# A change to a kernel

A Trainium2 kernel in raw Bass. Each change is traced through the code before it is run; then its result is given, and at the end why.

## The inputs

The reference program's inputs, by name, type and shape:

~~~text
x: float32 [64, 32, 512]
itok_B_0_15: int32 [64]
itok_B_0_31: int32 [64]
itok_Bx16_0_63: int32 [64, 16]
itok_B_207_1644: int32 [64]
L0_cond_weights: float32 [16, 32, 32]
L1_cond_weight: float32 [16, 512, 512]
L2_cond_weights: float32 [32, 32, 32]
L2_cond_biases: float32 [32, 1, 32]
L3_cond_Wq: float32 [4096, 512]
L3_cond_Wk: float32 [1024, 512]
L3_cond_Wv: float32 [1024, 512]
L3_cond_Wo: float32 [512, 4096]
L3_cond_q_norm_w: float32 [128]
L3_cond_k_norm_w: float32 [128]
L3_cond_k_cache: float32 [64, 32, 8, 128]
L3_cond_v_cache: float32 [64, 32, 8, 128]
~~~

## The kernel

This version passes the check below. Parts that the changes do not touch are left out, as marked.

~~~python
from contextlib import ExitStack
import numpy as np
import concourse.bass as bass
import concourse.mybir as mybir
ALU = mybir.AluOpType
ACT = mybir.ActivationFunctionType
F32 = mybir.dt.float32
F32R = mybir.dt.float32r
I32 = mybir.dt.int32
P = 128
B, S, HID = 64, 32, 512
ROWS = B * S
GB = P // S
G = B // GB
IC = HID // P
CONDS, SUBJ = 16, 32
D, HQ, HK = 128, 32, 8
REP = HQ // HK
PAGES, PSIZE, NPP = 64, 32, 16
# ... lines 20 to 22 left out
KVD = HK * D
RC = ROWS // 512
CB = B // RC
WV_EARLY = 1 + REP
THETA, EPS = 10000.0, 1e-6
SCALE = 1.0 / float(np.sqrt(D))
# ... lines 29 to 33 left out
def rope_frequencies():
    exponent = np.arange(0, D, 2, dtype=np.float32) / np.float32(D)
    f = (1.0 / THETA ** exponent.astype(np.float64)).astype(np.float32)
    return np.concatenate([f, f]).reshape(P, 1)
class Alloc:
    def __init__(self, nc, ctx, stage):
        self.nc, self.ctx, self.stage = nc, ctx, stage
    def sb(self, name, shape, dt=F32):
        return self.ctx.enter_context(self.nc.sbuf_tensor(f"{self.stage}_{name}", shape, dt))
    def ps(self, name, cols=512):
        return self.ctx.enter_context(self.nc.psum_tensor(f"{self.stage}_{name}", [P, cols], F32))
    def sem(self, name, n=None):
        if n is None:
            return self.ctx.enter_context(self.nc.semaphore(f"{self.stage}_{name}"))
        return [self.ctx.enter_context(self.nc.semaphore(f"{self.stage}_{name}{i}")) for i in range(n)]
def f32(ap):
    return ap.bitcast(F32)
def stage_prep(nc, weight1, cond, subj, w0, w2, bias2, ident, adapters, tables):
    cond_sb, subj_sb, w0_all, w2_all, bias_rows = tables
    R = 4
    with ExitStack() as ctx:
        a_ = Alloc(nc, ctx, "prep")
        natural = [a_.sb(f"natural{r}", [P, IC, HID]) for r in range(R)]
        turned = [a_.ps(f"turned{c}") for c in range(IC)]
        ident_steps = a_.sem("ident_steps")
        loaded = a_.sem("loaded", R)
        tables_loaded = a_.sem("tables_loaded")
        transposed = a_.sem("transposed")
        evacuated = a_.sem("evacuated", IC)
        block = ctx.enter_context(nc.Block())
        def load(sp, r, a):
            sp.dma_start(natural[r][:], weight1[bass.ds(a, 1)].rearrange(
                "a (oc p) i -> p (a oc) i", p=P)).then_inc(loaded[r], 16)
        @block.sync
        def _(sp):
            for r in range(R):
                load(sp, r, r)
            with sp.Fori(0, CONDS // R - 1) as i:
                for r in range(R):
                    sp.wait_ge(transposed, (i * R + (r + 1)) * IC)
# ... lines 74 to 82 left out
        def _(pool):
            nc.gpsimd.memset(ident[:], 0.0).then_inc(ident_steps, 1)
            pool.wait_ge(ident_steps, 1)
            nc.gpsimd.affine_select(out=ident[:], in_=ident[:], compare_op=ALU.not_equal, fill=1.0,
                                    base=0, pattern=[[-1, P]], channel_multiplier=1).then_inc(ident_steps, 1)
        @block.tensor
        def _(pe):
            pe.wait_ge(ident_steps, 2)
            def adapters_of(i, first):
                for r in range(R):
                    pe.wait_ge(loaded[r], i * 16 + 16)
                    for c in range(IC):
                        if r or not first:
                            pe.wait_ge(evacuated[c], i * R + r)
                        for oc in range(IC):
                            last = nc.tensor.transpose(turned[c][:, oc * P:(oc + 1) * P],
                                                       natural[r][:, oc, c * P:(c + 1) * P], ident[:])
# ... lines 100 to 104 left out
        def _(dve):
            with dve.Fori(0, CONDS) as a:
                for c in (0, 2):
                    dve.wait_ge(transposed, a * IC + (c + 1))
                    nc.vector.tensor_copy(adapters[:, bass.ds(a * IC + c, 1), :].rearrange("p a o -> p (a o)"),
                                          turned[c][:]).then_inc(evacuated[c], 1)
        @block.scalar
        def _(act):
            with act.Fori(0, CONDS) as a:
                for c in (1, 3):
                    act.wait_ge(transposed, a * IC + (c + 1))
# ... lines 116 to 122 stand in the diff
        a_ = Alloc(nc, ctx, "maps")
        cond_sb, subj_sb, w0_all, w2_all, bias_rows = tables
        bias_all = a_.sb("bias_all", [P, SUBJ])
        diag0 = [a_.sb(f"diag0_{u}", [P, P]) for u in range(2)]
        diag2 = [a_.sb(f"diag2_{u}", [P, P]) for u in range(2)]
        bias = [a_.sb(f"bias{u}", [P, 1]) for u in range(2)]
        slots = a_.sb("slots", [P, GB, IC, HID])
        xin = [a_.sb(f"xin{u}", [P, HID]) for u in range(2)]
        x12 = [a_.sb(f"x12_{u}", [P, HID]) for u in range(2)]
        x1t = [a_.sb(f"x1t{u}", [P, IC, P]) for u in range(2)]
        x3 = [a_.sb(f"x3_{u}", [P, HID]) for u in range(2)]
        x3t = [a_.sb(f"x3t{u}", [P, IC, P]) for u in range(2)]
        l0_ps, l1_ps, l2_ps = (a_.ps(f"l{n}") for n in range(3))
        x1t_ps = a_.ps("x1t_bank")
        x3t_ps = a_.ps("x3t_bank")
        bias_ps = a_.ps("bias_turned")
# ... lines 139 to 156 left out
        wv_loaded = a_.sem("wv_loaded")
# ... lines 158 to 169 left out
        def _(sp):
            for u in range(2):
                sp.dma_start(xin[u][:], x_rows[u * P:(u + 1) * P]).then_inc(xin_loaded[u], 16)
            load_wv(sp, wv, w_nat, slice(0, WV_EARLY), wv_loaded)
            sp.wait_ge(wv_loaded, 16)
            def store_x3(i, u):
                g = i * 2 + u
                sp.wait_ge(wv_loaded, 16)
                sp.wait_ge(x3_ready, g + 1)
                sp.dma_start(x3_dram[bass.ds(g * P, P)], x3[u % 2][:]).then_inc(x3_stored[u % 2], 16)
                sp.wait_ge(wv_loaded, 16)
                sp.wait_ge(x3t_ready, g + 1)
                sp.dma_start(x3t_dram[:, :, bass.ds(g * P, P)], x3t[u % 2][:]).then_inc(x3_stored[u % 2], 16)
            def step(i, u, first, last, last_pair=False):
                g = i * 2 + u
                if not last_pair:
                    sp.wait_ge(wv_loaded, 16)
                    sp.wait_ge(x1_ready, g + 1)
                    sp.dma_start(xin[u][:], x_rows[bass.ds((g + 2) * P, P)]).then_inc(xin_loaded[u], 16)
# ... lines 189 to 201 left out
        def _(pool):
# ... lines 203 to 206 left out
            def diagonals(i, u, first):
                g = i * 2 + u
                _, ids = nc.values_load_multi_w_load_instructions(
                    cond_sb[0:1, bass.ds(g * GB, GB)], engines=(mybir.EngineType.Pool,), min_val=0, max_val=CONDS - 1)
                _, subs = nc.values_load_multi_w_load_instructions(
                    subj_sb[0:1, bass.ds(g * GB, GB)], engines=(mybir.EngineType.Pool,), min_val=0, max_val=SUBJ - 1)
                if not first:
                    pool.wait_ge(l0_done, g - 1)
                for q in range(GB):
                    rows = slice(q * S, (q + 1) * S)
                    last = nc.gpsimd.tensor_copy(diag0[u][rows, q * S:(q + 1) * S],
                                                 w0_all[rows, bass.ds(ids[q], 1), :].rearrange("p n d -> p (n d)"))
# ... lines 219 to 221 left out
                for q in range(GB):
                    rows = slice(q * S, (q + 1) * S)
                    nc.gpsimd.tensor_copy(diag2[u][rows, q * S:(q + 1) * S],
                                          w2_all[rows, bass.ds(subs[q], 1), :].rearrange("p n d -> p (n d)"))
                    last = nc.gpsimd.tensor_copy(bias[u][rows, :], bias_all[rows, bass.ds(subs[q], 1)])
# ... lines 227 to 232 left out
        def adapters_of(etype, g, qs):
            _, ids = nc.values_load_multi_w_load_instructions(
                cond_sb[0:1, bass.ds(g * GB + qs[0], len(qs))], engines=(etype,), min_val=0, max_val=CONDS - 1)
            return zip(ids, qs)
        def fill_slots(copy, done, ids, half):
            for a, q in ids:
                copy(slots[:, q, half * HALF:(half + 1) * HALF].rearrange("p c o -> p (c o)"),
                     adapters[:, bass.ds(a * IC + half * HALF, HALF), :].rearrange("p c o -> p (c o)")).then_inc(done, 1)
# ... lines 241 to 279 left out
        def _(act):
            def copy(out, in_):
                return nc.scalar.activation(out, in_, ACT.Copy)
# ... lines 283 to 309 left out
        def _(pe):
            nc.tensor.transpose(bias_ps[:, 0:SUBJ], bias_rows.rearrange("n q d -> n (q d)"),
                                ident[0:SUBJ, 0:SUBJ]).then_inc(bias_steps, 1)
            pe.wait_ge(bias_steps, 2)
            def turn(bank, rows, done):
                for c in range(IC):
                    last = nc.tensor.transpose(bank[:, c * P:(c + 1) * P], rows[:, c * P:(c + 1) * P], ident[:])
# ... lines 317 to 323 left out
            def layer1(g, u, half):
                for filled in (slots_by_dve, slots_by_act):
                    pe.wait_ge(filled, g * 4 + (half * 2 + 2))
                for c in range(half * HALF, (half + 1) * HALF):
                    for q in range(GB):
                        last = nc.tensor.matmul(l1_ps[q * S:(q + 1) * S, :], x1t[u][:, c, q * S:(q + 1) * S],
                                                slots[:, q, c, :], start=(c == 0), stop=(c == IC - 1))
# ... lines 331 to 358 left out
            turn_x1(0, 0)
            groups(pe, step)
            turn_x3(G // 2, -1)
def stage_values(nc, wv, wq, wk, table, seqlens, freq, qw, kw, ident, x3t_hi, x3t_lo, rope, w_nat, stat, v_index,
# ... lines 363 to 369 stand in the diff
        wvt_hi = a_.sb("wvt_hi", [P, IC, KVD], F32R)
        wvt_lo = a_.sb("wvt_lo", [P, IC, KVD], F32R)
        slot_hi = [a_.sb(f"slot_hi{u}", [P, IC, P], F32R) for u in range(U)]
        slot_lo = [a_.sb(f"slot_lo{u}", [P, IC, P], F32R) for u in range(U)]
        v_out = [a_.sb(f"v_out{u}", [P, GB, HK // GB, D]) for u in range(U)]
# ... lines 375 to 377 left out
        seq_f = a_.sb("seq_f", [P, B])
        step_i = a_.sb("step_i", [P, S], I32)
        step_f = a_.sb("step_f", [P, S])
        turns, angle, cosine, sine = (rope[:, n, :] for n in range(4))
# ... lines 382 to 388 stand in the diff
        x3t_loaded = a_.sem("x3t_loaded", RC)
        x3t_hi_ready = a_.sem("x3t_hi_ready")
# ... lines 391 to 397 stand in the diff
        v_ready = a_.sem("v_ready", U)
        v_stored = a_.sem("v_stored", U)
        iotas = a_.sem("iotas")
        chain = a_.sem("chain")
# ... lines 402 to 407 stand in the diff
            split_rows(0)
            for h in range(WV_EARLY, HK):
                split_weights(h)
            for rc in range(1, RC):
                split_rows(rc)
        @block.sync
        def _(sp):
            for rc in range(RC):
                rows = slice(rc * 512, (rc + 1) * 512)
                sp.dma_start(f32(x3t_lo[:, :, rows]), x3t_dram[:, :, rows]).then_inc(x3t_loaded[rc], 16)
                if rc == 0:
                    load_wv(sp, wv, wv_nat, slice(WV_EARLY, HK), wv_loaded)
            sp.dma_start(seq_i[:], seqlens.rearrange("(o b) -> o b", o=1).to_broadcast([P, B])).then_inc(small_loaded, 16)
            sp.dma_start(pages_i[:], table.rearrange("(o b) n -> o b n", o=1).to_broadcast([P, B, NPP])).then_inc(small_loaded, 16)
            sp.dma_start(freq_sb[:], freq).then_inc(small_loaded, 16)
            sp.dma_start(wcol[:, 0:1], qw.rearrange("(p o) -> p o", o=1)).then_inc(small_loaded, 16)
            sp.dma_start(wcol[:, 1:2], kw.rearrange("(p o) -> p o", o=1)).then_inc(small_loaded, 16)
            for half in (slice(0, 64), slice(64, P)):
# ... lines 426 to 432 stand in the diff
                    sp.wait_ge(v_ready[u], (i + 1) * 2)
                    for b in range(GB):
                        sp.dma_start(vn_dram[bass.ds((i * U + u) * GB + b, 1)].rearrange("b q s h d -> s (b q) (h d)"),
                                     v_out[u][b * S:(b + 1) * S].rearrange("s q h d -> s q (h d)")).then_inc(v_stored[u], 16)
# ... lines 437 to 440 left out
        def _(pool):
# ... lines 442 to 447 left out
            def chunk(rc, first):
                pool.wait_ge(x3t_lo_ready, rc + 1)
                for gg in range(GC):
# ... lines 451 to 453 left out
                    for part, x in ((slot_hi, x3t_hi), (slot_lo, x3t_lo)):
                        nc.gpsimd.tensor_copy(part[u][:], f32(x[:, :, bass.ds((rc * GC + gg) * P, P)])).then_inc(slot_ready[u], 1)
            chunk(0, True)
            with pool.Fori(1, RC) as rc:
# ... lines 458 to 472 stand in the diff
                    u, before = gg % U, rc * (GC // U) + gg // U
                    pe.wait_ge(slot_ready[u], before * 2 + 2)
                    if gg >= U or not first:
                        pe.wait_ge(v_ready[u], before * 2)
                    for n in range(2):
                        for c in range(IC):
                            for k, (x, w) in enumerate(((slot_hi, wvt_hi), (slot_hi, wvt_lo), (slot_lo, wvt_hi))):
                                last = nc.tensor.matmul(v_ps[2 * u + n][:], x[u][:, c, :], w[:, c, n * 512:(n + 1) * 512],
                                                        start=(c == 0 and k == 0), stop=(c == IC - 1 and k == 2))
                    last.then_inc(v_done[u], 1)
            chunk(0, True)
            with pe.Fori(1, RC) as rc:
                chunk(rc, False)
# ... lines 486 to 493 stand in the diff
                act.wait_ge(x3t_loaded[rc], 16)
                nc.scalar.activation(x3t_hi[:, :, rows], f32(x3t_lo[:, :, rows]), ACT.Copy).then_inc(x3t_hi_ready, 1)
            split_all(split_weights, split_rows)
            def chunk(rc, first):
                for gg in range(GC):
# ... lines 499 to 502 left out
                    for n in range(2):
                        nc.scalar.activation(v_out[u][:, :, n, :], v_ps[2 * u + n].rearrange("p (q d) -> p q d", q=GB),
                                             ACT.Copy).then_inc(v_ready[u], 1)
# ... lines 506 to 509 left out
            nc.scalar.activation(cosine, turns, ACT.Sin).then_inc(sines, 1)
            with act.Fori(2, RC) as rc:
                chunk(rc, False)
        @block.vector
        def _(dve):
# ... lines 515 to 521 stand in the diff
                dve.wait_ge(x3t_hi_ready, rc + 1)
                nc.vector.tensor_tensor(x3t_lo[:, :, rows], f32(x3t_lo[:, :, rows]), f32(x3t_hi[:, :, rows]),
                                        ALU.subtract).then_inc(x3t_lo_ready, 1)
            split_all(split_weights, split_rows)
            dve.wait_ge(small_loaded, 16 * 9)
# ... lines 527 to 552 left out
            for c in range(PPT):
                rows = slice(c * PSIZE, (c + 1) * PSIZE)
                then(nc_v.tensor_scalar(v_index[rows, :, :], pages_i[rows, :, :].rearrange("p b (t c) -> p b t c", c=PPT)[:, :, :, c],
                                        float(PSIZE), row_f[rows, 0:1], ALU.mult, ALU.add))
            then(nc_v.tensor_copy(stat[:, :, HK], seq_f[:]))
            dve.wait_ge(sines, 2)
# ... lines 559 to 572 stand in the diff
        raw = [a_.sb(f"raw{n}", [P, 512]) for n in range(2)]
        q_squares = [[a_.sb(f"q_squares{v}{r}", [P, 512]) for r in range(REP)] for v in range(2)]
        k_squares = a_.sb("k_squares", [P, 512])
        by_cos = [a_.sb(f"by_cos{n}", [P, 512]) for n in range(2)]
        by_sin = [a_.sb(f"by_sin{n}", [P, 512]) for n in range(2)]
        q_out = [a_.sb(f"q_out{n}", [P, CB, REP, S]) for n in range(2)]
# ... lines 579 to 590 stand in the diff
        proj_done = a_.sem("proj_done")
        raw_ready = a_.sem("raw_ready")
        swapped = a_.sem("swapped")
        squared = a_.sem("squared")
        ksum_done = a_.sem("ksum_done")
# ... lines 596 to 607 left out
        def heads(engine, head):
# ... lines 609 to 612 left out
                    head(i * 2 + u, u, False, False)
            for u in range(2):
                head(HK - 2 + u, u, False, u == 1)
        @block.sync
# ... lines 617 to 624 stand in the diff
                    sp.dma_start(qt_dram[bass.ds(h, 1), :, rc * CB:(rc + 1) * CB, :].rearrange("h d b n -> d (h b n)"),
                                 q_out[rc % 2].rearrange("d b r s -> d (b r s)")).then_inc(q_stored[rc % 2], 16)
                    sp.wait_ge(k_scaled, h * RC + (rc + 1))
                    sp.dma_start(kn_dram[rc * CB:(rc + 1) * CB, :, bass.ds(h, 1), :].rearrange("b d h s -> d b (h s)"),
                                 k_out[rc % 2][:]).then_inc(k_stored[rc % 2], 16)
            heads(sp, head)
            for n in range(2):
                sp.wait_ge(q_stored[n], 16 * HK * (RC // 2))
# ... lines 633 to 647 stand in the diff
                pe.wait_ge(k_mean, chunk)
                nc.tensor.matmul(ksum_ps[:], ones[:], k_squares[:], start=True, stop=True).then_inc(ksum_done, 1)
            def sum_q(h, rc):
                chunk = h * RC + rc
                pe.wait_ge(squared, (chunk + 1) * M)
                pe.wait_ge(stat_turned, chunk)
                for r in range(REP):
# ... lines 655 to 657 left out
            def head(h, u, first, last_head):
                for t in range(TPH):
                    rc, m = divmod(t, M)
                    if rc == 0:
                        pe.wait_ge(w_ready, h * M + (m + 1))
                    if t >= RING or not first:
                        pe.wait_ge(squared, h * TPH + (t - RING + 1))
                    for c in range(IC):
                        for k, (w, x) in enumerate(((w_hi, x3t_hi), (w_hi, x3t_lo), (w_lo, x3t_hi))):
                            last = nc.tensor.matmul(proj_ps[t % RING][:], w[u][:, m, c, :], x[:, c, rc * 512:(rc + 1) * 512],
                                                    start=(c == 0 and k == 0), stop=(c == IC - 1 and k == 2))
                    last.then_inc(proj_done, 1)
                    if m == 2:
# ... lines 671 to 688 stand in the diff
                    rc, m = divmod(t, M)
                    act.wait_ge(proj_done, h * TPH + (t + 1))
                    if t >= 2 or not first:
                        act.wait_ge(products, h * TPH + (t - 1))
                    product = proj_ps[t % RING]
                    chunk = h * RC + rc
                    nc.scalar.activation(raw[t % 2][:], product[:], ACT.Copy).then_inc(raw_ready, 1)
                    if t >= 2 or not first:
                        act.wait_ge(rotated, h * TPH + (t - 1))
                    nc.scalar.activation(by_sin[t % 2][0:64], product[64:P], ACT.Copy)
                    nc.scalar.activation(by_sin[t % 2][64:P], product[0:64], ACT.Copy).then_inc(swapped, 1)
# ... lines 700 to 706 left out
                        nc.scalar.activation(q_squares[rc % 2][m - 1][:], product[:], ACT.Square).then_inc(squared, 1)
                    if rc == 1 and not last:
                        split_weights(h + 1, 1 - u, m)
                    if m == 3:
# ... lines 711 to 717 stand in the diff
        @block.vector
# ... lines 719 to 725 stand in the diff
                cols = slice(rc * 512, (rc + 1) * 512)
                cos, sin = (2, 3) if m == 0 else (0, 1)
                n = t % 2
                dve.wait_ge(raw_ready, h * TPH + (t + 1))
                if t >= 2 or not first:
                    dve.wait_ge(rotated, h * TPH + (t - 1))
                nc.vector.tensor_tensor(by_cos[n][:], raw[n][:], rope[:, cos, cols], ALU.mult)
                dve.wait_ge(swapped, h * TPH + (t + 1))
                nc.vector.tensor_tensor(by_sin[n][:], by_sin[n][:], rope[:, sin, cols], ALU.mult).then_inc(products, 1)
            def mean_k(h, rc, first):
# ... lines 736 to 738 left out
                nc.vector.tensor_scalar(k_rms[:], ksum_ps[:], 1.0 / D, EPS, ALU.mult, ALU.add).then_inc(k_mean, 1)
            def scale_k(h, rc):
# ... lines 741 to 743 left out
                dve.wait_ge(rotated, h * TPH + (rc * M + 1))
                kf = k_out[rc % 2].rearrange("d b s -> d (b s)")
                nc.vector.tensor_tensor(kf, kf, k_rms[:], ALU.mult).then_inc(k_scaled, 1)
            def keep_q(h, rc, first):
# ... lines 748 to 753 left out
                nc.vector.tensor_copy(stat[:, c * CB:(c + 1) * CB, bass.ds(h if rc >= 0 else h - 1, 1)],
                                      stat_t[:, :, 0:1]).then_inc(stat_ready, 1)
            def head(h, u, first, last):
                for t in range(TPH):
                    rc, m = divmod(t, M)
# ... lines 759 to 763 left out
                    if rc == 1 and not last:
                        split_weights(h + 1, 1 - u, m)
                    if m == 4:
                        scale_k(h, rc)
            for m in range(M):
                split_weights(0, 0, m)
            heads(dve, head)
# ... lines 771 to 773 left out
            nc.vector.tensor_scalar(qs, qs, 1.0 / D, EPS, ALU.mult, ALU.add).then_inc(k_mean, 1)
# ... lines 775 to 777 left out
        def _(pool):
            def head(h, u, first, last):
                for t in range(TPH):
                    rc, m = divmod(t, M)
# ... lines 782 to 794 left out
            heads(pool, head)
def stage_attention(nc, table, v_cache, ident, stat, v_index, kt, kn_dram, qt_dram, vn_dram, ot_dram):
    N = 2 * HK
    GH = 4
    RING = 8
# ... lines 800 to 811 left out
    with ExitStack() as ctx:
        a_ = Alloc(nc, ctx, "att")
# ... lines 814 to 821 left out
        new_values = [a_.sb(f"new_values{v}", [P, HK // GH, D]) for v in range(2)]
# ... lines 823 to 827 left out
        probs = a_.sb("probs", [P, RING, KEYS])
        low = [a_.sb(f"low{k}", [P, 1]) for k in range(RING)]
        total = [a_.sb(f"total{k}", [P, 1]) for k in range(RING)]
        inverse = a_.sb("inverse", [P, RING])
# ... lines 832 to 835 left out
        score_ps = a_.ps("score", 2 * BANK)
        turn_ps = a_.ps("turn")
        new_ps = a_.ps("new")
        o_ps = a_.ps("o", GH * BANK)
# ... lines 840 to 856 left out
        turned = a_.sem("turned")
# ... lines 858 to 867 left out
        def _(sp):
            sp.dma_start(pages_sb[:], table.rearrange("(o b) n -> o (b n)", o=1)).then_inc(pages_loaded, 16)
            sp.wait_ge(pages_ready, 1)
            def load_keys(v, b, i, first):
                _, pages = nc.values_load_multi_w_load_instructions(
                    pages_sb[0:1, bass.ds(b * NPP, NPP)], engines=(mybir.EngineType.SP,), min_val=0, max_val=PAGES - 1,
# ... lines 874 to 877 left out
                for n in range(NPP):
                    sp.dma_start(keys_raw[v][:, n], kt[bass.ds(pages[n], 1)].rearrange("n d h k -> d (n h) k")).then_inc(keys_loaded[v], 16)
                sp.dma_start(keys_raw[v][:, NPP], kn_dram[bass.ds(b, 1)].rearrange("b d h s -> d (b h) s")).then_inc(keys_loaded[v], 16)
                sp.dma_start(queries_raw[v][:], qt_dram[:, :, bass.ds(b, 1), :].rearrange("h d b n -> d h (b n)")).then_inc(keys_loaded[v], 16)
            def load_new_values(v, b, done, first):
# ... lines 883 to 885 left out
                sp.dma_start(new_values[v].rearrange("p h d -> p (h d)"),
                             vn_dram[bass.ds(b, 1)].rearrange("b q s h d -> (b q s) (h d)")).then_inc(new_loaded[v], 16)
            def store(v, i):
                sp.wait_ge(pages_loaded, 16)
                sp.wait_ge(o_ready, i * (N // GH) + (v + 1) * (HK // GH))
                sp.dma_start(ot_dram[bass.ds(i * 2 + v, 1)].rearrange("b d h n -> d (b h n)"),
# ... lines 892 to 914 left out
        def _(pool):
            nc.gpsimd.iota(key_no_i[:], pattern=[[1, L]], base=0, channel_multiplier=0).then_inc(iota_done, 1)
            v_rows = v_cache.rearrange("n k h d -> (n k) (h d)")
            def load(v, b, t):
                if t == 0:
                    nc.gpsimd.tensor_copy(v_rows_of[v][:], v_index[:, bass.ds(b, 1), :].rearrange("p b t -> p (b t)")).then_inc(index_ready, 1)
# ... lines 921 to 923 left out
                nc.gpsimd.indirect_dma_start(
                    values[v][:, t, :], None, v_rows,
                    bass.IndirectOffsetOnAxis(ap=v_rows_of[v][:, t:t + 1], axis=0)).then_inc(v_loaded[v], 16)
            def pair(i, first, last_pair):
                for n in range(N):
# ... lines 929 to 934 left out
                    k = n % RING
                    nc.gpsimd.tensor_tensor(probs[:, k, 0:L], probs[:, k, 0:L], inverse[:, k:k + 1].to_broadcast([P, L]),
                                            ALU.mult).then_inc(probs_ready, 1)
                    if n % GH == GH - 1:
                        heads = slice(k - GH + 1, k + 1)
                        nc.gpsimd.tensor_tensor(new_group[n // GH % 2][:], probs[:, heads, L:KEYS],
                                                inverse[:, heads].unsqueeze(2).to_broadcast([P, GH, S]), ALU.mult).then_inc(group_ready, 1)
# ... lines 942 to 948 left out
        def _(pe):
            def scores(i, n):
# ... lines 951 to 956 left out
                for pages, cols in ((slice(0, FIRST), slice(LEFT, 512)), (slice(FIRST, NPP + 1), slice(512, LEFT + KEYS))):
                    if h < NATIVE:
                        last = nc.tensor.matmul(score_ps[:, cols], queries_raw[j][:, h, :], keys_raw[j][:, pages, h, :],
# ... lines 960 to 962 left out
                    for k, (q, kt_) in enumerate(((queries_hi, keys_hi), (queries_hi, keys_lo), (queries_lo, keys_hi))):
                        last = nc.tensor.matmul(score_ps[:, cols], q[j][:, s, :], kt_[j][:, pages, s, :],
                                                start=(k == 0), stop=(k == 2))
                last.then_inc(scores_done, 1)
            def turn(i, n):
# ... lines 968 to 971 left out
                for t in range(PPT):
                    last = nc.tensor.transpose(turn_ps[:, t * P:(t + 1) * P], probs[:, m % RING, t * P:(t + 1) * P], ident[:])
                last.then_inc(turned, 1)
                if m % GH == GH - 1:
                    g = m // GH
                    pe.wait_ge(group_ready, back * (N // GH) + (g + 1))
                    nc.tensor.transpose(new_ps[:, 0:P], new_group[g % 2].rearrange("p h s -> p (h s)"), ident[:]).then_inc(new_turned, 1)
            def weigh(i, n):
# ... lines 980 to 988 left out
                for t in range(PPT):
                    last = nc.tensor.matmul(o, values[j][:, t, h * D:(h + 1) * D], probs_t[m % 2][:, t * P:(t + 1) * P],
                                            start=(t == 0), stop=False, skip_group_check=True)
                last.then_inc(weighed[m % 2], 1)
                if h % GH == GH - 1:
# ... lines 994 to 996 left out
                    for r in range(GH):
                        rows = slice(r * S, (r + 1) * S)
                        nc.tensor.matmul(o_ps[:, r * BANK:r * BANK + P], new_values[j][rows, h // GH, :], new_probs_t[g % 2][rows, :],
# ... lines 1000 to 1016 left out
        def _(act):
            def split(b, i, c, v):
                if c == 0:
                    act.wait_ge(keys_loaded[v], i * KLD + KLD)
                if c < NP:
                    nc.scalar.activation(keys_hi[v][:, PARTS[c]], keys_raw[v][:, PARTS[c], NATIVE:HK], ACT.Copy).then_inc(hi_ready, 1)
                else:
                    nc.scalar.activation(queries_hi[v][:], queries_raw[v][:, NATIVE:HK], ACT.Copy).then_inc(hi_ready, 1)
            def softmax(i, n):
                act.wait_ge(scores_masked, i * N + (n + 1))
                k = n % RING
                nc.scalar.activation(probs[:, k, :], probs[:, k, :], ACT.Exp, bias=low[k][:, 0:1], scale=-1.0,
                                     accum_out=total[k][:, 0:1]).then_inc(exp_done, 1)
            def new_part(i, n, first=False):
# ... lines 1031 to 1036 left out
                nc.scalar.activation(new_probs_t[g % 2][:], new_ps[:, 0:P], ACT.Copy).then_inc(new_kept, 1)
            def keep_o(i, n):
# ... lines 1039 to 1044 left out
                nc.scalar.activation(heads_out[j][:, (g % 2) * GH:(g % 2 + 1) * GH],
                                     o_ps.rearrange("d (h k) -> d h k", h=GH)[:, :, 0:P], ACT.Copy).then_inc(o_ready, 1)
# ... lines 1047 to 1069 left out
        def _(dve):
# ... lines 1071 to 1078 left out
            def columns(b, v):
                cols = stat[:, bass.ds(b, 1), :].rearrange("p b c -> p (b c)")
                nc.vector.reciprocal(batch_cols[v][:, 0:HK], cols[:, 0:HK])
                nc.vector.tensor_copy(batch_cols[v][:, HK:HK + 1], cols[:, HK:HK + 1]).then_inc(cols_ready, 1)
                dve.wait_ge(cols_ready, b + 1)
                nc.vector.tensor_scalar(mask[v][:, 0:L], key_no[:], batch_cols[v][:, HK:HK + 1], MASKED, ALU.is_ge, ALU.mult).then_inc(mask_ready, 1)
            def mask_scores(i, n, first):
                j, h = divmod(n, HK)
                k = n % RING
                if h == 0:
                    dve.wait_ge(mask_ready, i * 2 + (j + 1))
                if n % GH == 0 and (n >= RING or not first):
# ... lines 1091 to 1097 left out
            def main_part(i, n):
                m = n % N
                back = i if n >= 0 else i - 1
                dve.wait_ge(turned, i * N + (n + 1))
                dve.wait_ge(weighed[m % 2], back * (N // 2) + m // 2)
                nc.vector.tensor_copy(probs_t[m % 2][:], turn_ps[:]).then_inc(kept, 1)
            def invert(i, n):
                dve.wait_ge(exp_done, i * N + (n + 1))
                nc.vector.reciprocal(inverse[:, n % RING:n % RING + 1], total[n % RING][:]).then_inc(inverse_ready, 1)
# ... lines 1107 to 1134 left out
            pair(PAIRS - 1, False, True)
            main_part(PAIRS, -2)
            main_part(PAIRS, -1)
def stage_output(nc, wo, ident, ot_dram, x3_dram, out):
    STEPS = RC * HK
# ... lines 1140 to 1156 stand in the diff
        o_hi_ready = a_.sem("o_hi_ready")
        o_lo_ready = a_.sem("o_lo_ready")
        step_done = a_.sem("step_done")
        product_done = a_.sem("product_done")
        x3_loaded = a_.sem("x3_loaded", 2)
        y_ready = a_.sem("y_ready")
        y_stored = a_.sem("y_stored", 2)
        block = ctx.enter_context(nc.Block())
# ... lines 1165 to 1172 stand in the diff
            def load_x3(rc, g):
                sp.dma_start(y[g % 2][:], x3_dram[bass.ds((rc * GC + g) * P, P)]).then_inc(x3_loaded[g % 2], 16)
            load_wo(0, 0)
            load_o(0, 0)
            load_wo(1, 1)
            load_o(0, 1)
# ... lines 1179 to 1185 stand in the diff
            def next_x3(rc, g):
                sp.wait_ge(wo_loaded[0], 16)
                sp.wait_ge(y_stored[g % 2], rc * (8 * GC) + 16 * (g // 2))
                load_x3(rc + g // GC, g % GC)
            def end_chunk(rc, more):
                if more:
                    for h in range(2):
                        sp.wait_ge(wo_loaded[0], 16)
                        sp.wait_ge(o_lo_ready, rc * HK + (HK - 1 + h))
                        load_o(rc + 1, h)
                for g in range(GC):
                    if g >= 2:
                        next_x3(rc, g)
                    sp.wait_ge(wo_loaded[0], 16)
                    sp.wait_ge(y_ready, rc * GC + (g + 1))
                    sp.dma_start(out[bass.ds((rc * GC + g) * P, P)], y[g % 2][:]).then_inc(y_stored[g % 2], 16)
# ... lines 1202 to 1205 left out
            with sp.Fori(1, RC - 1) as rc:
                for h in range(2, HK):
                    sp.wait_ge(wo_loaded[0], 16)
# ... lines 1209 to 1212 left out
                sp.wait_ge(o_lo_ready, (RC - 1) * HK + (h - 1))
                load_o(RC - 1, h)
            end_chunk(RC - 1, False)
            for v in range(2):
# ... lines 1217 to 1230 stand in the diff
                    if h == 0 and not first:
                        pe.wait_ge(y_ready, (rc - 1) * GC + (g + 1))
                    rows = slice(g * GB, (g + 1) * GB)
                    for r in range(REP):
                        hq = h * REP + r
                        for k, (o, w) in enumerate(((o_hi, wot_hi), (o_hi, wot_lo), (o_lo, wot_hi))):
                            last = nc.tensor.matmul(y_ps[g][:], o[h % 2][:, r, rows].rearrange("d b s -> d (b s)"), w[:, hq, :],
                                                    start=(hq == 0 and k == 0), stop=(hq == HQ - 1 and k == 2))
                    if h == HK - 1:
# ... lines 1240 to 1249 stand in the diff
                for h in range(HK):
                    products(rc, h, False)
        def hi_is_free(engine, rc, h, first):
            if h >= 2:
                engine.wait_ge(step_done, rc * (HK - 1) + (h - 1))
            elif not first and h == 1:
                engine.wait_ge(product_done, rc * GC)
            elif not first:
                engine.wait_ge(step_done, rc * (HK - 1))
# ... lines 1259 to 1267 stand in the diff
                nc.scalar.activation(o_hi[h % 2][:], o_raw[h % 2].rearrange("d b r s -> d r b s"), ACT.Copy).then_inc(o_hi_ready, 1)
            split_weights(0)
            split(0, 0, True)
            for h in range(1, HK):
                split_weights(h)
                split(0, h, True)
            with act.Fori(1, RC) as rc:
                for h in range(HK):
                    split(rc, h, False)
        @block.vector
        def _(dve):
# ... lines 1279 to 1285 stand in the diff
                nc.vector.tensor_tensor(o_lo[h % 2][:], o_raw[h % 2].rearrange("d b r s -> d r b s"), f32(o_hi[h % 2][:]),
                                        ALU.subtract).then_inc(o_lo_ready, 1)
            def finish(rc, g):
                v = g % 2
# ... lines 1290 to 1297 left out
            for h in range(HK):
                split_weights(h)
# ... lines 1300 to 1306 left out
                chunk(rc, True)
            for h in range(2, HK):
                split(RC - 1, h)
            chunk(RC - 1, False)
# ... lines 1311 to 1316 stand in the diff
        return nc.dram_tensor(name, shape, F32, kind="Internal").ap()
    x3_dram = scratch("x3_rows", [ROWS, HID])
    x3t_dram = scratch("x3_cols", [P, IC, ROWS])
    vn_dram = scratch("v_new", [B, GB, S, HK // GB, D])
    kn_dram = scratch("k_new_t", [B, D, HK, S])
    qt_dram = scratch("q_t", [HK, D, B, REP * S])
    ot_dram = scratch("o_t", [B, D, HK, REP * S])
    with ExitStack() as ctx:
        ident = ctx.enter_context(nc.sbuf_tensor("ident", [P, P], F32))
        w_nat = ctx.enter_context(nc.sbuf_tensor("w_nat", [P, 1 + REP, HID], F32))
        with nc.sbuf_tensor("adapters", [P, CONDS * IC, HID], F32) as adapters, ExitStack() as ctx_tables:
# ... lines 1328 to 1330 left out
            stage_prep(nc, w1, cond, subj, w0, w2, b2, ident, adapters, tables)
            stage_maps(nc, x, wv, ident, adapters, tables, w_nat, x3_dram, x3t_dram)
        with nc.sbuf_tensor("stat", [P, B, HK + 1], F32) as stat, nc.sbuf_tensor("v_index", [P, B, PPT], I32) as v_index:
            with (nc.sbuf_tensor("x3t_hi", [P, IC, ROWS], F32R) as x3t_hi, nc.sbuf_tensor("x3t_lo", [P, IC, ROWS], F32R) as x3t_lo,
                  nc.sbuf_tensor("rope", [P, 4, ROWS], F32) as rope):
                stage_values(nc, wv, wq, wk, table, seqlens, freq, qw, kw, ident, x3t_hi, x3t_lo, rope, w_nat, stat, v_index,
                             x3t_dram, vn_dram)
                stage_projection(nc, wq, wk, ident, x3t_hi, x3t_lo, rope, w_nat, stat, qt_dram, kn_dram)
            stage_attention(nc, table, vc, ident, stat, v_index, kc, kn_dram, qt_dram, vn_dram, ot_dram)
        stage_output(nc, wo, ident, ot_dram, x3_dram, out.rearrange("b s t -> (b s) t"))
def kernel(**inputs):
    import concourse.bacc as bacc
    from concourse.bass_utils import run_bass_kernel_spmd
    nc = bacc.Bacc("TRN2", target_bir_lowering=False, num_devices=1)
# ... lines 1345 to 1352 stand in the diff
    arrays["rope_freq"] = rope_frequencies()
    freq = nc.dram_tensor("rope_freq", (P, 1), F32, kind="ExternalInput").ap()
    out = nc.dram_tensor("out", (B, S, HID), F32, kind="ExternalOutput").ap()
    program(nc, ins, freq, out)
    r = run_bass_kernel_spmd(nc, [arrays], core_ids=[0])
    return r.results[0]["out"]
~~~

## The check

Each version is built for the chip and then run in the instruction-level simulator with its race detector on. The run must end, and the outputs must be finite and agree with the reference within bounds. A version can fail by a data race, a semaphore race, a deadlock, NaN or inf, wrong values, a read of memory that it has not written, or a refusal by the build. The simulator fills memory that was never written with NaN and refuses most reads of bytes that still belong to an earlier tile.

## Change 1, to the kernel above

~~~diff
--- before.py
+++ after.py
@@ -116,7 +116,7 @@
                     nc.scalar.activation(adapters[:, bass.ds(a * IC + c, 1), :].rearrange("p a o -> p (a o)"),
                                          turned[c][:], ACT.Copy).then_inc(evacuated[c], 1)
 def load_wv(sp, wv, tile, heads, loaded):
-    sp.dma_start(tile[:], wv.rearrange("(h p) i -> p h i", p=P)[:, heads]).then_inc(loaded, 16)
+    sp.dma_start(tile[:], wv.rearrange("p h c e -> p h (c e)")[:, heads]).then_inc(loaded, 16)
 def stage_maps(nc, x, wv, ident, adapters, tables, w_nat, x3_dram, x3t_dram):
     HALF = IC // 2
     with ExitStack() as ctx:
@@ -363,7 +363,6 @@
                  x3t_dram, vn_dram):
     U = 2
     GC = G // RC
-    BANKS = 4
     with ExitStack() as ctx:
         a_ = Alloc(nc, ctx, "values")
         wv_nat = a_.sb("wv_nat", [P, HK - WV_EARLY, HID])
@@ -382,7 +381,6 @@
         pages_i = a_.sb("pages_i", [P, B, NPP], I32)
         row_i = a_.sb("row_i", [P, 1], I32)
         row_f = a_.sb("row_f", [P, 1])
-        w_ps = [a_.ps(f"w{n}") for n in range(BANKS)]
         v_ps = [a_.ps(f"v{u}{n}") for u in range(U) for n in range(2)]
         wv_loaded = a_.sem("wv_loaded")
         w_nat_loaded = a_.sem("w_nat_loaded")
@@ -391,7 +389,6 @@
         x3t_lo_ready = a_.sem("x3t_lo_ready")
         wv_hi_ready = a_.sem("wv_hi_ready")
         small_loaded = a_.sem("small_loaded")
-        w_turned = a_.sem("w_turned")
         w_ready = a_.sem("w_ready")
         slot_ready = a_.sem("slot_ready", U)
         v_done = a_.sem("v_done", U)
@@ -402,6 +399,8 @@
         reduced = a_.sem("reduced")
         sines = a_.sem("sines")
         block = ctx.enter_context(nc.Block())
+        def wv_rows(h):
+            return w_nat[:, h] if h < WV_EARLY else wv_nat[:, h - WV_EARLY]
         def split_all(split_weights, split_rows):
             for h in range(WV_EARLY):
                 split_weights(h)
@@ -426,7 +425,7 @@
                 partner = slice(64 - half.start, P - half.start)
                 sp.dma_start(wcol[half, 2:3], qw.rearrange("(p o) -> p o", o=1)[partner]).then_inc(small_loaded, 16)
                 sp.dma_start(wcol[half, 3:4], kw.rearrange("(p o) -> p o", o=1)[partner]).then_inc(small_loaded, 16)
-            sp.wait_ge(w_turned, WV_EARLY)
+            sp.wait_ge(w_ready, WV_EARLY)
             load_head_weights(sp, wq, wk, w_nat, 0, w_nat_loaded)
             with sp.Fori(0, G // U) as i:
                 for u in range(U):
@@ -458,15 +457,6 @@
                 chunk(rc, False)
         @block.tensor
         def _(pe):
-            for h in range(HK):
-                if h == WV_EARLY:
-                    pe.wait_ge(wv_loaded, 16)
-                rows = w_nat[:, h] if h < WV_EARLY else wv_nat[:, h - WV_EARLY]
-                if h >= BANKS:
-                    pe.wait_ge(w_ready, h - BANKS + 1)
-                for c in range(IC):
-                    last = nc.tensor.transpose(w_ps[h % BANKS][:, c * P:(c + 1) * P], rows[:, c * P:(c + 1) * P], ident[:])
-                last.then_inc(w_turned, 1)
             pe.wait_ge(w_ready, HK)
             def chunk(rc, first):
                 for gg in range(GC):
@@ -486,8 +476,9 @@
         @block.scalar
         def _(act):
             def split_weights(h):
-                act.wait_ge(w_turned, h + 1)
-                nc.scalar.activation(wvt_hi[:, :, h * D:(h + 1) * D], w_ps[h % BANKS].rearrange("p (c e) -> p c e", c=IC),
+                if h == WV_EARLY:
+                    act.wait_ge(wv_loaded, 16)
+                nc.scalar.activation(wvt_hi[:, :, h * D:(h + 1) * D], wv_rows(h).rearrange("p (c e) -> p c e", c=IC),
                                      ACT.Copy).then_inc(wv_hi_ready, 1)
             def split_rows(rc):
                 rows = slice(rc * 512, (rc + 1) * 512)
@@ -515,7 +506,7 @@
             def split_weights(h):
                 dve.wait_ge(wv_hi_ready, h + 1)
                 cols = slice(h * D, (h + 1) * D)
-                nc.vector.tensor_tensor(wvt_lo[:, :, cols], w_ps[h % BANKS].rearrange("p (c e) -> p c e", c=IC),
+                nc.vector.tensor_tensor(wvt_lo[:, :, cols], wv_rows(h).rearrange("p (c e) -> p c e", c=IC),
                                         f32(wvt_hi[:, :, cols]), ALU.subtract).then_inc(w_ready, 1)
             def split_rows(rc):
                 rows = slice(rc * 512, (rc + 1) * 512)
@@ -559,14 +550,14 @@
             for n, (src, w) in enumerate(((cosine, 0), (sine, 2), (cosine, 1), (sine, 3))):
                 then(nc_v.tensor_scalar(rope[:, n, :], src, wcol[:, w:w + 1], None, ALU.mult))
 def load_head_weights(sp, wq, wk, w_nat, h, loaded):
-    sp.dma_start(w_nat[:, 0, :], wk[bass.ds(h * D, D)]).then_inc(loaded, 16)
-    sp.dma_start(w_nat[:, 1:, :], wq[bass.ds(h * (REP * D), REP * D)].rearrange("(m p) i -> p m i", p=P)).then_inc(loaded, 16)
+    sp.dma_start(w_nat[:, 0, :], wk[bass.ds(h, 1)].rearrange("h p c e -> p (h c e)")).then_inc(loaded, 16)
+    sp.dma_start(w_nat[:, 1:, :], wq[bass.ds(h, 1)].rearrange("h p m c e -> p (h m) (c e)")).then_inc(loaded, 16)
 def stage_projection(nc, wq, wk, ident, x3t_hi, x3t_lo, rope, w_nat, stat, qt_dram, kn_dram):
     with ExitStack() as ctx:
         a_ = Alloc(nc, ctx, "proj")
         M = 1 + REP
         TPH = RC * M
-        RING = 4
+        RING = 5
         w_hi = [a_.sb(f"w_hi{u}", [P, M, IC, P], F32R) for u in range(2)]
         w_lo = [a_.sb(f"w_lo{u}", [P, M, IC, P], F32R) for u in range(2)]
         ones = a_.sb("ones", [P, P])
@@ -579,12 +570,10 @@
         k_out = [a_.sb(f"k_out{n}", [P, CB, S]) for n in range(2)]
         k_rms = a_.sb("k_rms", [P, 512])
         stat_t = a_.sb("stat_t", [P, CB, S])
-        w_ps = [a_.ps(f"w{n}") for n in range(2)]
         proj_ps = [a_.ps(f"proj{k}") for k in range(RING)]
         ksum_ps = a_.ps("ksum")
         qsum_ps = a_.ps("qsum")
         w_loaded = a_.sem("w_loaded")
-        w_turned = a_.sem("w_turned")
         w_hi_ready = a_.sem("w_hi_ready")
         w_ready = a_.sem("w_ready")
         ones_ready = a_.sem("ones_ready")
@@ -617,8 +606,8 @@
         def _(sp):
             def head(h, u, first, last):
                 if not last:
-                    sp.wait_ge(w_turned, M)
-                    sp.wait_ge(w_turned, h * M + M)
+                    sp.wait_ge(w_ready, M)
+                    sp.wait_ge(w_ready, h * M + M)
                     load_head_weights(sp, wq, wk, w_nat, h + 1, w_loaded)
                 for rc in range(RC):
                     sp.wait_ge(rotated, h * TPH + (rc + 1) * M)
@@ -633,15 +622,6 @@
                 sp.wait_ge(k_stored[n], 16 * HK * (RC // 2))
         @block.tensor
         def _(pe):
-            def turn_weights(h, u, m, first=False):
-                if m == 0 and not first:
-                    pe.wait_ge(w_loaded, h * 32)
-                n = (u * M + m) % 2
-                if m >= 2 or not first:
-                    pe.wait_ge(w_ready, h * M + (m - 1))
-                for c in range(IC):
-                    last = nc.tensor.transpose(w_ps[n][:, c * P:(c + 1) * P], w_nat[:, m, c * P:(c + 1) * P], ident[:])
-                last.then_inc(w_turned, 1)
             def sum_k(h, rc):
                 chunk = h * RC + rc
                 pe.wait_ge(squared, chunk * M + 1)
@@ -671,18 +651,15 @@
                         sum_k(h, rc)
                     if m == 1 and (rc or not first):
                         sum_q(h, rc - 1)
-                    if rc == 1 and not last_head:
-                        turn_weights(h + 1, 1 - u, m)
-            for m in range(M):
-                turn_weights(0, 0, m, True)
             pe.wait_ge(ones_ready, 1)
             heads(pe, head)
             sum_q(HK, -1)
         @block.scalar
         def _(act):
-            def split_weights(h, u, m):
-                act.wait_ge(w_turned, h * M + (m + 1))
-                nc.scalar.activation(w_hi[u][:, m].rearrange("p c e -> p (c e)"), w_ps[(u * M + m) % 2][:],
+            def split_weights(h, u, m, first=False):
+                if m == 0 and not first:
+                    act.wait_ge(w_loaded, h * 32)
+                nc.scalar.activation(w_hi[u][:, m].rearrange("p c e -> p (c e)"), w_nat[:, m, :],
                                      ACT.Copy).then_inc(w_hi_ready, 1)
             def head(h, u, first, last):
                 for t in range(TPH):
@@ -711,7 +688,7 @@
                         act.wait_ge(k_mean, h * RC + (rc + 1))
                         nc.scalar.activation(k_rms[:], k_rms[:], ACT.Sqrt).then_inc(k_root, 1)
             for m in range(M):
-                split_weights(0, 0, m)
+                split_weights(0, 0, m, True)
             heads(act, head)
             act.wait_ge(k_mean, HK * RC + 1)
             nc.scalar.activation(stat[:, :, 0:HK], stat[:, :, 0:HK], ACT.Sqrt).then_inc(k_root, 1)
@@ -719,7 +696,7 @@
         def _(dve):
             def split_weights(h, u, m):
                 dve.wait_ge(w_hi_ready, h * M + (m + 1))
-                nc.vector.tensor_tensor(w_lo[u][:, m].rearrange("p c e -> p (c e)"), w_ps[(u * M + m) % 2][:],
+                nc.vector.tensor_tensor(w_lo[u][:, m].rearrange("p c e -> p (c e)"), w_nat[:, m, :],
                                         f32(w_hi[u][:, m]).rearrange("p c e -> p (c e)"), ALU.subtract).then_inc(w_ready, 1)
             def rotate(h, t, first):
                 rc, m = divmod(t, M)
@@ -1140,17 +1117,15 @@
     GC = 512 // P
     with ExitStack() as ctx:
         a_ = Alloc(nc, ctx, "out")
-        wo_nat = [a_.sb(f"wo_nat{v}", [P, IC, REP * D]) for v in range(2)]
+        wo_raw = [a_.sb(f"wo_raw{v}", [P, REP, HID]) for v in range(2)]
         wot_hi = a_.sb("wot_hi", [P, HQ, HID], F32R)
         wot_lo = a_.sb("wot_lo", [P, HQ, HID], F32R)
         o_raw = [a_.sb(f"o_raw{v}", [P, CB, REP, S]) for v in range(2)]
         o_hi = [a_.sb(f"o_hi{v}", [P, REP, CB, S], F32R) for v in range(2)]
         o_lo = [a_.sb(f"o_lo{v}", [P, REP, CB, S], F32R) for v in range(2)]
         y = [a_.sb(f"y_rows{v}", [P, HID]) for v in range(2)]
-        w_ps = [a_.ps(f"w{n}") for n in range(REP)]
         y_ps = [a_.ps(f"y{g}") for g in range(GC)]
         wo_loaded = a_.sem("wo_loaded", 2)
-        turned = a_.sem("turned")
         w_hi_ready = a_.sem("w_hi_ready")
         w_ready = a_.sem("w_ready")
         o_loaded = a_.sem("o_loaded", 2)
@@ -1165,8 +1140,7 @@
         @block.sync
         def _(sp):
             def load_wo(v, h):
-                sp.dma_start(wo_nat[v][:], wo.rearrange("(c p) e -> p c e", p=P)[:, :, h * (REP * D):(h + 1) * (REP * D)]
-                             ).then_inc(wo_loaded[v], 16)
+                sp.dma_start(wo_raw[v][:], wo[bass.ds(h, 1)].rearrange("h p r o -> p (h r) o")).then_inc(wo_loaded[v], 16)
             def load_o(rc, h):
                 sp.dma_start(o_raw[h % 2].rearrange("d b r s -> d b (r s)"),
                              ot_dram[bass.ds(rc * CB, CB), :, h, :].rearrange("b d n -> d b n")).then_inc(o_loaded[h % 2], 16)
@@ -1179,7 +1153,7 @@
             for g in range(2):
                 load_x3(0, g)
             for h in range(2, HK):
-                sp.wait_ge(turned, (h - 1) * REP)
+                sp.wait_ge(w_ready, (h - 1) * REP)
                 load_wo(h % 2, h)
                 sp.wait_ge(o_lo_ready, h - 1)
                 load_o(0, h)
@@ -1217,14 +1191,6 @@
                 sp.wait_ge(y_stored[v], 16 * RC * (GC // 2))
         @block.tensor
         def _(pe):
-            def turn_weights(h):
-                pe.wait_ge(wo_loaded[h % 2], 16 * (h // 2) + 16)
-                for r in range(REP):
-                    if h:
-                        pe.wait_ge(w_ready, (h - 1) * REP + (r + 1))
-                    for c in range(IC):
-                        last = nc.tensor.transpose(w_ps[r][:, c * P:(c + 1) * P], wo_nat[h % 2][:, c, r * D:(r + 1) * D], ident[:])
-                    last.then_inc(turned, 1)
             def products(rc, h, first):
                 pe.wait_ge(o_lo_ready, rc * HK + (h + 1))
                 for g in range(GC):
@@ -1240,10 +1206,7 @@
                         last.then_inc(product_done, 1)
                 if h < HK - 1:
                     last.then_inc(step_done, 1)
-            turn_weights(0)
             for h in range(HK):
-                if h < HK - 1:
-                    turn_weights(h + 1)
                 pe.wait_ge(w_ready, (h + 1) * REP)
                 products(0, h, True)
             with pe.Fori(1, RC) as rc:
@@ -1259,9 +1222,9 @@
         @block.scalar
         def _(act):
             def split_weights(h):
+                act.wait_ge(wo_loaded[h % 2], 16 * (h // 2) + 16)
                 for r in range(REP):
-                    act.wait_ge(turned, h * REP + (r + 1))
-                    nc.scalar.activation(wot_hi[:, h * REP + r, :], w_ps[r][:], ACT.Copy).then_inc(w_hi_ready, 1)
+                    nc.scalar.activation(wot_hi[:, h * REP + r, :], wo_raw[h % 2][:, r, :], ACT.Copy).then_inc(w_hi_ready, 1)
             def split(rc, h, first):
                 act.wait_ge(o_loaded[h % 2], rc * (8 * HK) + (16 * (h // 2) + 16))
                 hi_is_free(act, rc, h, first)
@@ -1279,7 +1242,7 @@
             def split_weights(h):
                 for r in range(REP):
                     dve.wait_ge(w_hi_ready, h * REP + (r + 1))
-                    nc.vector.tensor_tensor(wot_lo[:, h * REP + r, :], w_ps[r][:], f32(wot_hi[:, h * REP + r, :]),
+                    nc.vector.tensor_tensor(wot_lo[:, h * REP + r, :], wo_raw[h % 2][:, r, :], f32(wot_hi[:, h * REP + r, :]),
                                             ALU.subtract).then_inc(w_ready, 1)
             def split(rc, h):
                 dve.wait_ge(o_hi_ready, rc * HK + (h + 1))
@@ -1311,6 +1274,13 @@
 INPUTS = ["x", "itok_B_0_15", "itok_B_0_31", "itok_Bx16_0_63", "itok_B_207_1644", "L0_cond_weights",
           "L1_cond_weight", "L2_cond_weights", "L2_cond_biases", "L3_cond_Wq", "L3_cond_Wk", "L3_cond_Wv",
           "L3_cond_Wo", "L3_cond_q_norm_w", "L3_cond_k_norm_w", "L3_cond_k_cache", "L3_cond_v_cache"]
+LAYOUTS = {
+    "L3_cond_k_cache": lambda a: a.transpose(0, 3, 2, 1),
+    "L3_cond_Wv": lambda a: a.reshape(HK, D, IC, P).transpose(3, 0, 2, 1),
+    "L3_cond_Wk": lambda a: a.reshape(HK, D, IC, P).transpose(0, 3, 2, 1),
+    "L3_cond_Wq": lambda a: a.reshape(HK, REP, D, IC, P).transpose(0, 4, 1, 3, 2),
+    "L3_cond_Wo": lambda a: a.reshape(HID, HK, REP, D).transpose(1, 3, 2, 0),
+}
 def program(nc, ins, freq, out):
     (x, cond, subj, table, seqlens, w0, w1, w2, b2, wq, wk, wv, wo, qw, kw, kc, vc) = ins
     def scratch(name, shape):
@@ -1345,8 +1315,8 @@
     arrays, ins = {}, []
     for name in INPUTS:
         a = np.asarray(inputs[name])
-        if name == "L3_cond_k_cache":
-            a = a.transpose(0, 3, 2, 1)
+        if name in LAYOUTS:
+            a = LAYOUTS[name](a)
         a = np.ascontiguousarray(a)
         arrays[name] = a
         ins.append(nc.dram_tensor(name, a.shape, mybir.dt.from_np(a.dtype), kind="ExternalInput").ap())
~~~

### Trace

1. Hunks in order.
 - `load_wv`: DRAM view of `wv`, now 4-D; the tile is `w_nat` or `wv_nat`.
 - `stage_values`: `BANKS`, four `w_ps` banks and `w_turned` go; `wv_rows(h)` is added; SP waits `w_ready` instead of `w_turned`.
 - The PE transposes there go; ACT and DVE `split_weights` read `wv_rows(h)` in SBUF, and ACT gains the `wv_loaded` wait.
 - `load_head_weights`: new DRAM views of `wk` and `wq`.
 - `stage_projection`: `RING` 4 to 5; two `w_ps` banks and `w_turned` go; SP waits `w_ready`; PE `turn_weights` goes; ACT waits `w_loaded` and reads `w_nat`, and DVE reads `w_nat`.
 - `stage_output`: `wo_nat` becomes `wo_raw`; four `w_ps` banks and `turned` go; SP waits `w_ready`, ACT waits `wo_loaded`; ACT and DVE read `wo_raw`.
 - `LAYOUTS`: host transposes of Wv, Wk, Wq, Wo; the k_cache entry is as before.

2. Wv values and shapes. `a.reshape(HK, D, IC, P).transpose(3, 0, 2, 1)` gives element [p,h,c,d] = Wv[h*128+d, c*128+p]. The view "p h c e -> p h (c e)" is [128, 8, 512]. `[:, 0:5]` fills `w_nat` [128,5,512] and `[:, 5:8]` fills `wv_nat` [128,3,512]. The old path transposed `rows[:, c*P:(c+1)*P]`, which has partition d and column p, into [p, c*128+d]. Splitting `wv_rows(h)` as "p (c e) -> p c e" gives the same [p,c,d], and it is stored at `wvt_hi[:, :, h*D:(h+1)*D]`. Values agree.

3. Wk and Wq. Wk becomes [HK,P,IC,D], so `wk[ds(h,1)]` as "p (h c e)" is [128,512], equal to `w_nat[:, 0, :]`. Wq becomes [HK,P,REP,IC,D], so "p (h m) (c e)" is [128,4,512], equal to `w_nat[:, 1:, :]`. Does merging the size-1 `h` break on its stride? The passing line `qt_dram[bass.ds(h, 1), ...].rearrange("h d b n -> d (h b n)")` merges a length-one axis past a moved axis in the same way. The old query row was h*512 + m*128 + d; the new reshape (HK,REP,D) indexes the same row. `w_hi[u][:, m]` flattened over (c e) matches the former bank columns c*128+d.

4. Wo. The reshape (HID,HK,REP,D) and transpose (1,3,2,0) give [h,d,r,o] = Wo[o, (h*4+r)*128+d]. The old transpose of `wo_nat[:, c, r*D:(r+1)*D]` landed at [d, c*128+p], that is [d,o]. `wo_raw` is [128,4,512], 8192 bytes a partition, the same as `wo_nat`. Values and space agree.

5. Values stage, first reads. ACT h=0..4 reads `w_nat` with no wait. Who wrote it? `stage_maps` loads it with `load_wv(sp, wv, w_nat, slice(0, WV_EARLY), wv_loaded)` and SP does `sp.wait_ge(wv_loaded, 16)` inside that block; the removed PE transposes read the same bytes from the next block. At h=5 ACT executes `act.wait_ge(wv_loaded, 16)` on this stage's semaphore, raised by the SP load after rc=0. ACT h=6 and 7 follow on the same engine. DVE h=5 waits `wv_hi_ready` ≥ 6, raised by ACT after that wait. The chain covers both readers.

6. Can the head-weight load overwrite `w_nat` while Wv is still read? SP waits `w_ready` ≥ 5. DVE raises it once per h in order, so 5 means h=0..4 are read by DVE. Each of those followed `wv_hi_ready` ≥ h+1, so the ACT reads completed too. The old wait on `w_turned` covered only PE; the new one covers both present readers. Cycle check: h 0..4 on ACT need no SP event after the early load, and DVE needs only ACT. SP passes, then serves the V stores. PE still waits `w_ready` 8, which needs the `wv_nat` load that SP issued before its wait. No cycle.

7. Projection, first head. ACT `split_weights(0, 0, m, True)` reads `w_nat` without a wait. `w_nat_loaded` is signalled in the previous stage; the line that waits for it is among those left out, and the removed PE code also called `turn_weights(0, 0, m, True)` unguarded. DVE waits `w_hi_ready` 1..5 and raises `w_ready` to 5.

8. Later heads. SP at h=0 waits `w_ready` 5 and issues two DMAs, `w_loaded` to 32. ACT at rc=1, m=0 (t=5) calls `split_weights(1, 1, 0)` and waits 1*32. Both DMAs share one semaphore; could a partial sum meet the wait? The Trainium skill's DMA page warns that increments of several in-flight DMAs can fill a smaller count, but 32 is the complete sum of the two. The next pair is issued after `w_ready` ≥ 1*5+5, hence after DVE's five reads, after ACT's five splits, after ACT's wait. At h=6 the same call waits 7*32=224; at h=7 `not last` skips it. The counts close.

9. `w_hi[1-u]` reuse: ACT writes it at t=5 of head h, after `proj_done` ≥ h*20+6. Matmuls complete in program order by the skill, so all of head h-1's reads are finished. DVE's write to `w_lo[1-u]` follows `w_hi_ready`, so it inherits that order.

10. `RING` 5. TPH = 4*5 = 20 and 20 % 5 = 0, so bank t%5 carries over between heads. First head: t=5 waits `squared` ≥ 1, the reading of t=0; t=19 waits 15, the reading of t=14. Head 1, t=0: waits 20-4=16, the reading of t=15, which held bank 0. The index is exact. `squared` rises once per t, as `sum_q`'s `(chunk + 1) * M` also assumes. ACT is the engine that reads `product` in the printed lines, and the square that raises it is the last read of the tile.

11. Does PE running one tile further ahead expose another buffer? `ksum_ps` is guarded by `k_mean`, `qsum` by `stat_turned`, and ACT's squares are written only after `proj_done` for their own t, behind PE's earlier sums. `raw` and `by_sin` are guarded by `products` and `rotated`. None rests on 4.

12. Could ACT's wait at t=5 close a cycle? SP must issue the load for head h+1 after the stores of head h-1, whose `rotated` and `k_scaled` need only tiles of head h-1. ACT has passed those. The old ACT stopped on `w_turned` at this same place. No cycle.

13. Banks: projection 5+1+1=7 of 8, values 4 `v_ps`, output 4 `y_ps`. No two pieces share one.

14. Output stage. SP loads h=0 and 1. ACT h=0 waits `wo_loaded[0]` 16, splits r=0..3; DVE raises `w_ready` to 4. SP at h=2 waits (2-1)*4=4, so head 0 is read by both engines before slot 0 is refilled; ACT h=2 waits 32. At h=7 SP waits 24 (heads 0..5 read), and ACT waits `wo_loaded[1]` 64, the fourth load. The wait order also keeps each increment after the previous ACT wait.

15. Cycle there? ACT's `split(0, 2, True)` needs `step_done` 1, from products(0,0), which needs `w_ready` 4 and `o_lo_ready` 1. SP's `o_lo_ready` ≥ 1 after load_wo(2) needs only the first split. PE no longer transposes ahead, so it only waits less. DVE's order between weights and rows in part of this stage is left out and not changed.

16. Operand legality. ACT copies SBUF fp32 to an F32R tile, as `x3t_hi` does; DVE subtracts two SBUF operands that both start at partition 0, so the skill's different-quadrant hang does not apply. `f32(wvt_hi[...])` shapes [128,4,128] match `wv_rows(h)` split. `ident` remains loaded and is harmless where unused.

17. Weighing: no fault found. The riskiest new access is ACT and DVE reading `w_nat` directly while SP refills it, closed by `sp.wait_ge(w_ready, h * M + M)` and `act.wait_ge(w_loaded, h * 32)`. Remaining doubt lies in left-out lines. The forecast is a pass.

Verdict before the run: it passes the check (chance of passing: 90 in 100).

### Result

The version passed the check. It also gave the right result on a Trainium2 chip.

## Why change 1 passed

A near version failed with a data race:

~~~text
PsumBankConflict: PSUM bank conflict (core 0): Activation READ(proj_proj0) and the earlier PE WRITE(proj_proj0) both use PSUM bank 0, partitions 0-31, and nothing orders them: the earlier instruction is PE instruction #1320 and engine Activation is only synchronized with PE instructions through #1301.
Prior Instruction I-3888 :  PE Matmult out=[dt.float32@proj_proj0_set:[[512, 128], [1, 512]]] in=[dt.float32r@x3t_hi_set+4096:[[8192, 128], [1, 512]], dt.float32r@proj_w_hi1_set+256:[[2560, 128], [1, 128]]] start_tensor_calc=False stop_tensor_calc=False tile_size=(128, 128) tile_position=(0, 0) 
[cut]
~~~

From that version to this one:

~~~diff
--- before.py
+++ after.py
@@ -558,5 +558,5 @@
         M = 1 + REP
         TPH = RC * M
-        RING = 6
+        RING = 5
         w_hi = [a_.sb(f"w_hi{u}", [P, M, IC, P], F32R) for u in range(2)]
         w_lo = [a_.sb(f"w_lo{u}", [P, M, IC, P], F32R) for u in range(2)]
~~~

The place most likely to break is the reuse of projection banks across heads. PE writes `proj_ps[t % RING]`, and `t` restarts at 0 for each head, while the guard counts across heads: `pe.wait_ge(squared, h * TPH + (t - RING + 1))`. `TPH = RC * M` is 4*5 = 20.

The rule comes from the code: the guard names the bank's previous tile only if RING divides TPH. With `RING = 5`, t=0 of head 1 waits for 16, the read of t=15, and 15 % 5 = 0 is the same bank.

With `RING = 6`, 20 % 6 = 2. At head 1, t=0 waits for 20 - 5 = 15, the read of t=14 in bank 2. Bank 0 last held t=18, which Activation may still be reading. The message fits: PE writes `proj_proj0` with `proj_w_hi1_set+256`, which is m=0, c=2 of an odd head, so t=0. The pair's Activation instruction is cut, but it is likely the read of t=18. The last matmul of t=18, the 12 of t=19 and the seventh of t=0 lie 19 apart, as do #1301 and #1320.

The Trainium skill's PSUM page says such an overlap raises an error on the chip. The near version has no chip run shown.

The trace in hindsight. The forecast was right. Step 10 decided it: "20 % 5 = 0, so bank t%5 carries over between heads", with the wait of 16 worked out for head 1. That is exactly what the near version lacks. Step 7 rested on left-out lines for the wait on `w_nat_loaded`, and step 10 partly on left-out squares when it called the square the tile's last read. Step 15 left open the order of part of the output stage on DVE. The simulator's pass, with its race detector on, leaves no fault at these places that the check could see. The chip run gave the right result, but it does not by itself prove every ordering.

To carry over. When a change alters the depth of a ring whose index restarts in each outer trip while its semaphore guard counts across trips, check that the depth divides the tiles per trip, and work the guard out for the first tile of the second trip.
